# A change to a kernel

A Trainium2 kernel in raw Bass. Each change is traced through the code before it is run; then its result is given, and at the end why.

## The inputs

The reference program's inputs, by name, type and shape:

~~~text
x: float32 [8, 128, 16, 16]
L0_conv_Wq: float32 [128, 128]
L0_conv_bq: float32 [128]
L0_conv_Wk: float32 [128, 128]
L0_conv_bk: float32 [128]
L0_conv_Wv: float32 [128, 128]
L0_conv_bv: float32 [128]
L1_conv_w_in: float32 [256, 128]
L1_conv_b_in: float32 [256]
L1_conv_dw_w: float32 [224, 1, 7, 7]
L1_conv_dw_b: float32 [224]
L1_conv_pw0_w: float32 [64, 32]
L1_conv_pw0_b: float32 [64]
L1_conv_pw1_w: float32 [128, 64]
L1_conv_pw1_b: float32 [128]
L1_conv_w_out: float32 [128, 128]
L1_conv_b_out: float32 [128]
~~~

## The kernel

This version passes the check below.

~~~python
from contextlib import ExitStack
import concourse.bass as bass
from concourse import mybir
F32 = mybir.dt.float32
ALU = mybir.AluOpType
ACT = mybir.ActivationFunctionType
AX_X = mybir.AxisListType.X
C = 128
B, H, W = 8, 16, 16
HW = H * W
NTOK = B * HW
S = 4
GN = 4
K = 7
PAD = K // 2
GC = C // H
PITCH = W + PAD
ROW = 160
BW = B * W
CH = 512
NCH = NTOK // CH
IPC = CH // HW
QUAD = 4
EPS = 1e-5
POOL_CHUNKS = (0, 1)
POOL_RESIDUAL = (2, 3)
ACT_IMAGES = (3, 5, 7)
WARM = (8, 3, 6, 8, 3, 3, 6)
HEAD_QUADS = (1, 2)
ACT_QUAD = 3
COUT = 16
PW0_AFTER = 8
OFF_BLOCK = -1e30
DIMS = (C // 4, C // 2, C)
NGR = [d // GC for d in DIMS]
G0 = [0, NGR[0], NGR[0] + NGR[1]]
NG = sum(NGR)
NQ = NG // QUAD
EARLY = [("wq", C), ("wk", C), ("wv", C), ("ident", C), ("offmask", C), ("blk", GC),
         ("bq", 1), ("bk", 1), ("bv", 1), ("b_inA", 1), ("b_inB", 1), ("pw0_b", 1), ("pw1_b", 1),
         ("b_out", 1), ("eps", 1), ("dw_b", NG)]
LATE = [("w_in", 2 * C), ("pw0", DIMS[1]), ("pw1", C), ("w_out", C)]
def columns(layout):
    at, out = 0, {}
    for name, n in layout:
        out[name] = (at, at + n)
        at += n
    return out, at
E_COL, E_N = columns(EARLY)
L_COL, L_N = columns(LATE)
def build(nc, x, gavg, early, late, taps, out):
    with ExitStack() as ctx:
        def sb(name, shape):
            return ctx.enter_context(nc.sbuf_tensor(name, shape, F32))
        def sem(name):
            return ctx.enter_context(nc.semaphore(name))
        x_sb = sb("x_sb", [C, B, H, W])
        x1 = sb("x1", [C, B, H, W])
        x1n = sb("x1n", [C, B, HW])
        g_sb = sb("g_sb", [C, C])
        e_sb = sb("e_sb", [C, E_N])
        l_sb = sb("l_sb", [C, L_N])
        taps_sb = sb("taps_sb", [C, NG, K, H])
        toep = sb("toep", [C, NG, K, GC, H])
        abcA = sb("abcA", [C, H, ROW])
        abcB = sb("abcB", [C, H, ROW])
        cin = sb("cin", [C, NG, ROW])
        cout = x1n[:, :, :].rearrange("p b n -> p (b n)").rearrange("p (g n) -> p g n", n=BW)
        dw = [sb("dw0", [C, H, BW]),
              x_sb[:, :, :, :].rearrange("p b h w -> p (b h w)").rearrange("p (h n) -> p h n", h=H),
              sb("dw2", [C, H, BW])]
        staged = sb("staged", [C, 2 * IPC, H, W])
        room = [[t[:, :, :].rearrange("p h n -> p (h n)"), 0] for t in (dw[0], dw[2])]
        def tmp(*shape):
            n = 1
            for d in shape:
                n *= d
            r = next(r for r in room if r[1] + n <= NTOK)
            at, r[1] = r[1], r[1] + n
            names = "abc"[:len(shape)]
            dims = {m: d for m, d in zip(names, shape)}
            return r[0][:, at:at + n].rearrange(f"p ({' '.join(names)}) -> p {' '.join(names)}", **dims)
        st = sb("st", [C, B, 6])
        colsum = tmp(B, H, S)
        sums = tmp(2, B, H)
        pairs = tmp(len(POOL_CHUNKS) * IPC, HW // 2)
        dev = sb("dev", [C, B, 2])
        dev2 = sb("dev2", [C, B, 2])
        vpart = sb("vpart", [C, B, 2])
        std = sb("std", [C, B])
        warm = sb("warm", [C, 3])
        a1 = sb("a1", [C, B])
        b1 = sb("b1", [C, B])
        scaled = tmp(2, B, H)
        normed = tmp(2, B, H)
        q_sb = tmp(C)
        k_sb = tmp(C)
        v_sb = tmp(C)
        score = tmp(C)
        nmax = sb("nmax", [C, 1])
        probs = tmp(C)
        rsum = sb("rsum", [C, 1])
        rinv = sb("rinv", [C, 1])
        pnorm = tmp(C)
        pT = tmp(C)
        o_sb = tmp(B, H)
        mdiff = sb("mdiff", [C, B])
        msum = sb("msum", [C, B])
        m2 = sb("m2", [C, B])
        rcen = tmp(B, H)
        rsq = sb("rsq", [C, B])
        within = sb("within", [C, B])
        yrow = tmp(B, H)
        ysum = sb("ysum", [C, B])
        yd = tmp(B, H)
        yd2 = tmp(B, H)
        yq = sb("yq", [C, B])
        v2 = sb("v2", [C, B])
        std2 = sb("std2", [C, B])
        a2 = sb("a2", [C, B])
        b2 = sb("b2", [C, B])
        bank = [ctx.enter_context(nc.psum_tensor(f"bank{i}", [C, CH], F32)) for i in range(8)]
        conv_bank = [bank[4], bank[5], bank[6]]
        psM, psV = bank[6], bank[7]
        psQ, psK, psVt, psS = bank[0], bank[1], bank[2], bank[3]
        psP, psO = bank[4], bank[0]
        unread = bank[5]
        def ecol(name, rows=C):
            a, b = E_COL[name]
            return e_sb[0:rows, a:b]
        def lcol(name, rows=C):
            a, b = L_COL[name]
            return l_sb[0:rows, a:b]
        x_in = [sem(f"x_in{i}") for i in range(NCH)]
        gavg_in, early_in, late_in = sem("gavg_in"), sem("early_in"), sem("late_in")
        taps_in = [sem(f"taps_in{i}") for i in range(3)]
        pairs_done, colsum_pool = sem("pairs_done"), sem("colsum_pool")
        stats_done, mean_ps, vpart_done, var_ps = sem("stats_done"), sem("mean_ps"), sem("vpart_done"), sem("var_ps")
        std_done, std2_done = sem("std_done"), sem("std2_done")
        normed_done, qk_ps, v_ps, q_done, k_done, v_done = (
            sem("normed_done"), sem("qk_ps"), sem("v_ps"), sem("q_done"), sem("k_done"), sem("v_done"))
        score_ps, score_done, exp_done, pnorm_done = sem("score_ps"), sem("score_done"), sem("exp_done"), sem("pnorm_done")
        pT_ps, pT_done, o_ps = sem("pT_ps"), sem("pT_done"), sem("o_ps")
        ysum_done, mean2_ps, v2_done, var2_ps = sem("ysum_done"), sem("mean2_ps"), sem("v2_done"), sem("var2_ps")
        affine_done = sem("affine_done")
        x1n_dve, x1n_act = sem("x1n_dve"), sem("x1n_act")
        inA_ps, inB_ps, inA_done, inB_done = sem("inA_ps"), sem("inB_ps"), sem("inA_done"), sem("inB_done")
        toep_dve, toep_pool, toep_act = sem("toep_dve"), sem("toep_pool"), sem("toep_act")
        o_done, x1_pool, x1_biased, staged_done = sem("o_done"), sem("x1_pool"), sem("x1_biased"), sem("staged_done")
        cin_in = [sem(f"cin_in{g}") for g in range(NG)]
        conv_ps, conv_done = sem("conv_ps"), sem("conv_done")
        dw_in = [sem(f"dw_in{i}") for i in range(3)]
        h0_done, pw0_ps, h1_done, pw1_ps, h2_done, out_ps = (
            sem("h0_done"), sem("pw0_ps"), sem("h1_done"), sem("pw1_ps"), sem("h2_done"), sem("out_ps"))
        y_done = [sem("y_pool"), sem("y_dve")]
        stored = sem("stored")
        dve_step = sem("dve_step")
        pads_done = sem("pads_done")
        x1n_need = []
        for k in range(NCH):
            upto = range((k + 1) * IPC)
            x1n_need.append((len([b for b in upto if b not in ACT_IMAGES]), len([b for b in upto if b in ACT_IMAGES])))
        def inner(t):
            return t[:, :, PAD:PAD + B * PITCH].rearrange("p h (b s) -> p b h s", s=PITCH)[:, :, :, 0:W]
        def pair(t, k):
            return t[:, :, k * IPC * W:(k + 1) * IPC * W]
        def toep_ready(q):
            if q in HEAD_QUADS:
                return toep_pool, HEAD_QUADS.index(q) + 1
            if q == ACT_QUAD:
                return toep_act, 1
            return toep_dve, len([i for i in range(q + 1) if i not in HEAD_QUADS and i != ACT_QUAD])
        block = ctx.enter_context(nc.Block())
        @block.sync
        def _(sp):
            for k in range(NCH):
                sp.dma_start(x_sb[:, k * IPC:(k + 1) * IPC, :, :].rearrange("c b h w -> c b (h w)"),
                             x[k * IPC:(k + 1) * IPC].rearrange("b c h w -> c b (h w)")).then_inc(x_in[k], 16)
            sp.dma_start(e_sb[:, :], early).then_inc(early_in, 16)
            for s in range(3):
                sp.dma_start(taps_sb[:, G0[s]:G0[s] + NGR[s]], taps[:, G0[s]:G0[s] + NGR[s]]).then_inc(taps_in[s], 16)
            sp.dma_start(l_sb[:, :], late).then_inc(late_in, 16)
            sp.wait_ge(pads_done, 1)
            for s, (tile, base, ready) in enumerate(((abcA, DIMS[0], inA_done), (abcA, 2 * DIMS[0], inA_done),
                                                     (abcB, 0, inB_done))):
                sp.wait_ge(ready, NCH)
                for j in range(NGR[s]):
                    g = G0[s] + j
                    sp.dma_start(cin[:, g, :], tile[base + j:base + j + NGR[s] * (GC - 1) + 1:NGR[s], :, :]
                                 ).then_inc(cin_in[g], 16)
            for k in range(NCH):
                sp.wait_ge(y_done[k // 2], k % 2 + 1)
                sp.dma_start(out[k * IPC:(k + 1) * IPC].rearrange("b c h w -> c b (h w)"),
                             x1[:, k * IPC:(k + 1) * IPC, :, :].rearrange("c b h w -> c b (h w)")
                             ).then_inc(stored, 16)
            sp.wait_ge(stored, 16 * NCH)
        @block.gpsimd
        def _(pool):
            for k in POOL_CHUNKS:
                im = slice(k * IPC, (k + 1) * IPC)
                pool.wait_ge(x_in[k], 16)
                xs = x_sb[:, im].rearrange("p b h w -> p (b h w)").rearrange("p (n s) -> p n s", s=2)
                nc.gpsimd.tensor_tensor(pairs[:, im], xs[:, :, 0], xs[:, :, 1], ALU.add).then_inc(pairs_done, 1)
                pool.wait_ge(pairs_done, k + 1)
                ps = pairs[:, im].rearrange("p b n -> p (b n)").rearrange("p (n s) -> p n s", s=2)
                nc.gpsimd.tensor_tensor(colsum[:, im].rearrange("p b h v -> p (b h v)"), ps[:, :, 0], ps[:, :, 1],
                                        ALU.add).then_inc(colsum_pool, 1)
            nc.gpsimd.memset(abcA[:, :, :], 0.0)
            nc.gpsimd.memset(abcB[:, :, :], 0.0).then_inc(pads_done, 1)
            pool.wait_ge(early_in, 16)
            for q in HEAD_QUADS:
                if (q + 1) * QUAD > G0[1]:
                    pool.wait_ge(taps_in[1], 16)
                for c in range(GC):
                    if q == HEAD_QUADS[-1] and c == GC // 2:
                        pool.wait_ge(o_done, 1)
                        for k in POOL_RESIDUAL:
                            im = slice(k * IPC, (k + 1) * IPC)
                            nc.gpsimd.tensor_tensor(
                                x1[:, im].rearrange("p b h w -> p (b h) w"),
                                x_sb[:, im].rearrange("p b h w -> p (b h) w"),
                                o_sb[:, im].rearrange("p b h -> p (b h)").unsqueeze(2).to_broadcast(
                                    [C, IPC * H, W]), ALU.add).then_inc(x1_pool, 1)
                    last = nc.gpsimd.tensor_scalar(
                        toep[:, q * QUAD:(q + 1) * QUAD, :, c, :], taps_sb[:, q * QUAD:(q + 1) * QUAD],
                        ecol("blk")[:, c:c + 1], 1.0, ALU.mult, ALU.mult)
                last.then_inc(toep_pool, 1)
            pool.wait_ge(x1n_dve, B - len(ACT_IMAGES))
            pool.wait_ge(x1n_act, len(ACT_IMAGES))
            pool.wait_ge(x1_pool, len(POOL_RESIDUAL))
            for k in range(NCH):
                im = slice(k * IPC, (k + 1) * IPC)
                nc.gpsimd.tensor_scalar(x1[:, im], x1[:, im], ecol("b_out"), 1.0, ALU.add, ALU.mult
                                        ).then_inc(x1_biased, 1)
            for g in range(G0[2]):
                s = 0 if g < G0[1] else 1
                j = g - G0[s]
                pool.wait_ge(conv_done, g + 1)
                pool.dma_start(dw[s][j:j + NGR[s] * (GC - 1) + 1:NGR[s], :, :], cout[:, g % COUT, :]
                               ).then_inc(dw_in[s], 16)
            pool.wait_ge(x1_biased, NCH)
            for k in range(2):
                im = slice(k * IPC, (k + 1) * IPC)
                pool.wait_ge(staged_done, k + 1)
                nc.gpsimd.tensor_tensor(x1[:, im], x1[:, im], staged[:, im], ALU.add).then_inc(y_done[0], 1)
        @block.scalar
        def _(act):
            act.dma_start(g_sb[:, :], gavg).then_inc(gavg_in, 16)
            act.wait_ge(gavg_in, 16)
            nc.scalar.activation(warm[:, 0:1], g_sb[:, 0:1], ACT.Sqrt)
            act.wait_ge(early_in, 16)
            act.wait_ge(var_ps, 1)
            nc.scalar.activation(std[:, :], psV[:, 0:B], ACT.Sqrt, bias=ecol("eps")).then_inc(std_done, 1)
            nc.scalar.activation(warm[:, 1:2], g_sb[:, 0:1], ACT.Exp)
            act.wait_ge(qk_ps, 1)
            nc.scalar.activation(q_sb[:, :], psQ[:, 0:C], ACT.Identity, bias=ecol("bq")).then_inc(q_done, 1)
            act.wait_ge(v_ps, 1)
            nc.scalar.copy(v_sb[:, :], psVt[:, 0:C]).then_inc(v_done, 1)
            act.wait_ge(score_done, 1)
            nc.scalar.activation(probs[:, :], score[:, :], ACT.Exp, bias=nmax[:, :], accum_out=rsum[:, :]
                                 ).then_inc(exp_done, 1)
            nc.scalar.activation(warm[:, 2:3], g_sb[:, 0:1], ACT.Sqrt)
            act.wait_ge(taps_in[2], 16)
            for c in range(GC):
                ins = nc.scalar.activation(toep[:, ACT_QUAD * QUAD:(ACT_QUAD + 1) * QUAD, :, c, :],
                                           taps_sb[:, ACT_QUAD * QUAD:(ACT_QUAD + 1) * QUAD], ACT.Copy,
                                           scale=ecol("blk")[:, c:c + 1])
            ins.then_inc(toep_act, 1)
            act.wait_ge(var2_ps, 1)
            nc.scalar.activation(std2[:, :], psV[:, 0:B], ACT.Sqrt, bias=ecol("eps"), scale=8.0 / (GN * HW)
                                 ).then_inc(std2_done, 1)
            act.wait_ge(affine_done, 1)
            for b in ACT_IMAGES:
                if b // IPC in POOL_RESIDUAL:
                    act.wait_ge(x1_pool, len(POOL_RESIDUAL))
                nc.scalar.activation(x1n[:, b, :], x1[:, b, :, :].rearrange("p h w -> p (h w)"), ACT.Identity,
                                     bias=b2[:, b:b + 1], scale=a2[:, b:b + 1]).then_inc(x1n_act, 1)
            act.wait_ge(pads_done, 1)
            for k in range(NCH):
                act.wait_ge(inA_ps, k + 1)
                nc.scalar.activation(inner(abcA)[:, k * IPC:(k + 1) * IPC],
                                     bank[k][:, :].rearrange("p (b h w) -> p b h w", b=IPC, h=H),
                                     ACT.Identity, bias=ecol("b_inA")).then_inc(inA_done, 1)
            def send_back(g):
                j = g - G0[2]
                act.wait_ge(conv_done, g + 1)
                act.dma_start(dw[2][j:j + NGR[2] * (GC - 1) + 1:NGR[2], :, :], cout[:, g % COUT, :]
                              ).then_inc(dw_in[2], 16)
            act.wait_ge(inB_ps, NCH)
            for g in range(NG):
                if g >= COUT:
                    s = max(i for i in range(3) if G0[i] <= g - COUT)
                    act.wait_ge(dw_in[s], 16 * NGR[s])
                act.wait_ge(conv_ps, g + 1)
                nc.scalar.activation(cout[:, g % COUT, :], conv_bank[g % 3][:, 0:BW], ACT.Identity,
                                     bias=ecol("dw_b")[:, g:g + 1]).then_inc(conv_done, 1)
                if g >= G0[2]:
                    send_back(g)
            for k in range(2):
                act.wait_ge(out_ps, k + 1)
                nc.scalar.copy(staged[:, k * IPC:(k + 1) * IPC],
                               bank[4 + k][:, :].rearrange("p (h b w) -> p b h w", h=H, b=IPC)
                               ).then_inc(staged_done, 1)
        @block.vector
        def _(dve):
            steps = [0]
            def link(ins):
                steps[0] += 1
                ins.then_inc(dve_step, 1)
                dve.wait_ge(dve_step, steps[0])
            def matrices(q):
                s = max(i for i in range(3) if G0[i] <= q * QUAD)
                dve.wait_ge(taps_in[s], 16)
                for c in range(GC):
                    ins = nc.vector.tensor_scalar(
                        toep[:, q * QUAD:(q + 1) * QUAD, :, c, :], taps_sb[:, q * QUAD:(q + 1) * QUAD],
                        ecol("blk")[:, c:c + 1], None, ALU.mult)
                ins.then_inc(toep_dve, 1)
            for k in range(NCH):
                dve.wait_ge(x_in[k], 16)
                for b in range(k * IPC, (k + 1) * IPC):
                    nc.vector.bn_stats(st[:, b, :], x_sb[:, b, :, :].rearrange("p h w -> p (h w)")
                                       ).then_inc(stats_done, 1)
            def column_sums(k):
                im = slice(k * IPC, (k + 1) * IPC)
                return nc.vector.tensor_reduce(
                    colsum[:, im], x_sb[:, im].rearrange("p b h (v s) -> p b h v s", s=S), AX_X, ALU.add)
            column_sums(2)
            dve.wait_ge(stats_done, B)
            dve.wait_ge(mean_ps, 1)
            link(nc.vector.tensor_tensor(dev[:, :, :], st[:, :, 1:6:3],
                                         psM[:, 0:B].unsqueeze(2).to_broadcast([C, B, 2]), ALU.subtract))
            link(nc.vector.tensor_tensor(dev2[:, :, :], dev[:, :, :], dev[:, :, :], ALU.mult))
            nc.vector.scalar_tensor_tensor(vpart[:, :, :], st[:, :, 2:6:3], 2.0 / HW, dev2[:, :, :],
                                           ALU.mult, ALU.add).then_inc(vpart_done, 1)
            link(column_sums(3))
            dve.wait_ge(colsum_pool, len(POOL_CHUNKS))
            link(nc.vector.tensor_reduce(
                sums[:, 0, :, :], colsum[:, :, :, :].rearrange("p b (u s) v -> p (b u) v s", s=S), AX_X, ALU.add))
            dve.wait_ge(std_done, 1)
            link(nc.vector.reciprocal(a1[:, :], std[:, :]))
            nc.vector.scalar_tensor_tensor(b1[:, :], psM[:, 0:B], -1.0, a1[:, :], ALU.mult, ALU.mult)
            def normalise(half):
                link(nc.vector.tensor_tensor(scaled[:, half, :, :], sums[:, half, :, :],
                                             a1[:, :].unsqueeze(2).to_broadcast([C, B, H]), ALU.mult))
                nc.vector.scalar_tensor_tensor(normed[:, half, :, :], scaled[:, half, :, :], 1.0 / H,
                                               b1[:, :].unsqueeze(2).to_broadcast([C, B, H]),
                                               ALU.mult, ALU.add).then_inc(normed_done, 1)
            normalise(0)
            link(nc.vector.tensor_reduce(sums[:, 1, :, :], colsum[:, :, :, :], AX_X, ALU.add))
            normalise(1)
            dve.wait_ge(early_in, 16)
            link(nc.vector.tensor_tensor(mdiff[:, :], st[:, :, 1], st[:, :, 4], ALU.subtract))
            nc.vector.tensor_tensor(msum[:, :], st[:, :, 1], st[:, :, 4], ALU.add)
            nc.vector.tensor_tensor(m2[:, :], st[:, :, 2], st[:, :, 5], ALU.add)
            dve.wait_ge(qk_ps, 2)
            nc.vector.tensor_scalar(k_sb[:, :], psK[:, 0:C], ecol("bk"), None, ALU.add).then_inc(k_done, 1)
            link(nc.vector.tensor_tensor(mdiff[:, :], mdiff[:, :], mdiff[:, :], ALU.mult))
            link(nc.vector.scalar_tensor_tensor(rcen[:, :, :], msum[:, :].unsqueeze(2).to_broadcast([C, B, H]),
                                                -W / 2.0, sums[:, 1, :, :], ALU.mult, ALU.add))
            dve.wait_ge(score_ps, 1)
            link(nc.vector.scalar_tensor_tensor(score[:, :], psS[:, 0:C], float(C) ** -0.5, ecol("offmask"),
                                                ALU.mult, ALU.add))
            nc.vector.tensor_reduce(nmax[:, :], score[:, :], AX_X, ALU.max, negate=True).then_inc(score_done, 1)
            link(nc.vector.scalar_tensor_tensor(m2[:, :], mdiff[:, :], HW / 4.0, m2[:, :], ALU.mult, ALU.add))
            link(nc.vector.tensor_tensor(rcen[:, :, :], rcen[:, :, :], rcen[:, :, :], ALU.mult))
            link(nc.vector.tensor_reduce(rsq[:, :], rcen[:, :, :], AX_X, ALU.add))
            link(nc.vector.scalar_tensor_tensor(within[:, :], rsq[:, :], -1.0 / W, m2[:, :], ALU.mult, ALU.add))
            nc.vector.tensor_scalar(within[:, :], within[:, :], 0.0, None, ALU.max)
            dve.wait_ge(exp_done, 1)
            link(nc.vector.reciprocal(rinv[:, :], rsum[:, :]))
            nc.vector.tensor_scalar(pnorm[:, :], probs[:, :], rinv[:, :], None, ALU.mult).then_inc(pnorm_done, 1)
            dve.wait_ge(pT_ps, 1)
            nc.vector.tensor_copy(pT[:, :], psP[:, 0:C]).then_inc(pT_done, 1)
            dve.wait_ge(o_ps, 1)
            nc.vector.tensor_scalar(o_sb[:, :, :].rearrange("p b h -> p (b h)"), psO[:, 0:C], ecol("bv"),
                                    float(W), ALU.add, ALU.mult).then_inc(o_done, 1)
            dve.wait_ge(o_done, 1)
            link(nc.vector.scalar_tensor_tensor(yrow[:, :, :], sums[:, 1, :, :], 1.0 / W, o_sb[:, :, :],
                                                ALU.mult, ALU.add))
            nc.vector.tensor_reduce(ysum[:, :], yrow[:, :, :], AX_X, ALU.add).then_inc(ysum_done, 1)
            def residual(k):
                im = slice(k * IPC, (k + 1) * IPC)
                return nc.vector.tensor_tensor(
                    x1[:, im].rearrange("p b h w -> p (b h) w"), x_sb[:, im].rearrange("p b h w -> p (b h) w"),
                    o_sb[:, im].rearrange("p b h -> p (b h)").unsqueeze(2).to_broadcast([C, IPC * H, W]), ALU.add)
            residual(0)
            dve.wait_ge(mean2_ps, 1)
            link(nc.vector.scalar_tensor_tensor(yd[:, :, :], psM[:, 0:B].unsqueeze(2).to_broadcast([C, B, H]),
                                                -8.0 / (GN * H), yrow[:, :, :], ALU.mult, ALU.add))
            link(nc.vector.tensor_tensor(yd2[:, :, :], yd[:, :, :], yd[:, :, :], ALU.mult))
            link(nc.vector.tensor_reduce(yq[:, :], yd2[:, :, :], AX_X, ALU.add))
            nc.vector.scalar_tensor_tensor(v2[:, :], yq[:, :], float(W), within[:, :], ALU.mult, ALU.add
                                           ).then_inc(v2_done, 1)
            link(residual(1))
            dve.wait_ge(std2_done, 1)
            link(nc.vector.reciprocal(a2[:, :], std2[:, :]))
            ins = nc.vector.scalar_tensor_tensor(b2[:, :], psM[:, 0:B], -8.0 / (GN * H), a2[:, :],
                                                 ALU.mult, ALU.mult)
            ins.then_inc(affine_done, 1)
            dve.wait_ge(affine_done, 1)
            for b in range(B):
                if b == POOL_RESIDUAL[0] * IPC:
                    dve.wait_ge(x1_pool, len(POOL_RESIDUAL))
                if b not in ACT_IMAGES:
                    nc.vector.tensor_scalar(x1n[:, b, :], x1[:, b, :, :].rearrange("p h w -> p (h w)"),
                                            a2[:, b:b + 1], b2[:, b:b + 1], ALU.mult, ALU.add
                                            ).then_inc(x1n_dve, 1)
            matrices(0)
            dve.wait_ge(pads_done, 1)
            for k in range(NCH):
                dve.wait_ge(inB_ps, k + 1)
                nc.vector.tensor_scalar(inner(abcB)[:, k * IPC:(k + 1) * IPC],
                                        bank[4 + k][:, :].rearrange(
                                            "p (b h w) -> p b h w", b=IPC, h=H),
                                        ecol("b_inB"), None, ALU.add).then_inc(inB_done, 1)
            matrices(4)
            dve.wait_ge(inA_done, NCH)
            dve.wait_ge(dw_in[0], 16 * NGR[0])
            for k in range(NCH):
                at = pair(dw[0][0:DIMS[0]], k).rearrange("p h (b w) -> p b h w", w=W)
                nc.vector.tensor_tensor(at, inner(abcA)[0:DIMS[0], k * IPC:(k + 1) * IPC], at, ALU.mult
                                        ).then_inc(h0_done, 1)
            matrices(5)
            matrices(6)
            for s, ps_done, bias, done in ((1, pw0_ps, "pw0_b", h1_done), (2, pw1_ps, "pw1_b", h2_done)):
                dve.wait_ge(dw_in[s], 16 * NGR[s])
                for k in range(NCH):
                    at = pair(dw[s][0:DIMS[s]], k)
                    dve.wait_ge(ps_done, k + 1)
                    nc.vector.scalar_tensor_tensor(
                        at, bank[k][0:DIMS[s], :].rearrange("p (h n) -> p h n", h=H), ecol(bias, DIMS[s]), at,
                        ALU.add, ALU.mult).then_inc(done, 1)
            dve.wait_ge(x1_biased, NCH)
            for k in range(2, NCH):
                im = slice(k * IPC, (k + 1) * IPC)
                dve.wait_ge(out_ps, k + 1)
                nc.vector.tensor_tensor(x1[:, im], x1[:, im],
                                        bank[4 + k][:, :].rearrange("p (h b w) -> p b h w", h=H, b=IPC), ALU.add
                                        ).then_inc(y_done[1], 1)
        @block.tensor
        def _(pe):
            mm = nc.tensor.matmul
            gavg = g_sb[:, :]
            def keep_warm(n):
                for _ in range(n):
                    mm(unread[:, 0:C], gavg, gavg, start=True, stop=True)
            pe.wait_ge(gavg_in, 16)
            keep_warm(WARM[0])
            pe.wait_ge(stats_done, B)
            mm(psM[:, 0:B], gavg, st[:, :, 1], start=True, stop=False)
            mm(psM[:, 0:B], gavg, st[:, :, 4], start=False, stop=True).then_inc(mean_ps, 1)
            keep_warm(WARM[1])
            pe.wait_ge(vpart_done, 1)
            mm(psV[:, 0:B], gavg, vpart[:, :, 0], start=True, stop=False)
            mm(psV[:, 0:B], gavg, vpart[:, :, 1], start=False, stop=True).then_inc(var_ps, 1)
            keep_warm(WARM[2])
            pe.wait_ge(early_in, 16)
            pe.wait_ge(normed_done, 1)
            mm(psQ[:, 0:C], ecol("wq"), normed[:, 0, :, :], start=True, stop=True).then_inc(qk_ps, 1)
            mm(psK[:, 0:C], ecol("wk"), normed[:, 0, :, :], start=True, stop=True).then_inc(qk_ps, 1)
            pe.wait_ge(normed_done, 2)
            mm(psVt[:, 0:C], normed[:, 1, :, :], ecol("wv"), start=True, stop=True).then_inc(v_ps, 1)
            pe.wait_ge(q_done, 1)
            pe.wait_ge(k_done, 1)
            mm(psS[:, 0:C], q_sb[:, :], k_sb[:, :], start=True, stop=True).then_inc(score_ps, 1)
            keep_warm(WARM[3])
            pe.wait_ge(pnorm_done, 1)
            nc.tensor.transpose(psP[:, 0:C], pnorm[:, :], ecol("ident")).then_inc(pT_ps, 1)
            pe.wait_ge(pT_done, 1)
            pe.wait_ge(v_done, 1)
            mm(psO[:, 0:C], v_sb[:, :], pT[:, :], start=True, stop=True).then_inc(o_ps, 1)
            keep_warm(WARM[4])
            pe.wait_ge(ysum_done, 1)
            mm(psM[:, 0:B], gavg, ysum[:, :], start=True, stop=True).then_inc(mean2_ps, 1)
            keep_warm(WARM[5])
            pe.wait_ge(v2_done, 1)
            mm(psV[:, 0:B], gavg, v2[:, :], start=True, stop=True).then_inc(var2_ps, 1)
            keep_warm(WARM[6])
            pe.wait_ge(late_in, 16)
            for k in range(NCH):
                pe.wait_ge(x1n_dve, x1n_need[k][0])
                if x1n_need[k][1]:
                    pe.wait_ge(x1n_act, x1n_need[k][1])
                mm(bank[k][:, :], lcol("w_in")[:, 0:C], x1n[:, k * IPC:(k + 1) * IPC, :], start=True, stop=True
                   ).then_inc(inA_ps, 1)
            for k in range(NCH):
                mm(bank[4 + k][:, :], lcol("w_in")[:, C:2 * C], x1n[:, k * IPC:(k + 1) * IPC, :],
                   start=True, stop=True).then_inc(inB_ps, 1)
            for g in range(NG):
                pe.wait_ge(cin_in[g], 16)
                if g % QUAD == 0:
                    pe.wait_ge(*toep_ready(g // QUAD))
                if g < 3:
                    pe.wait_ge(inB_done, g + 1)
                else:
                    pe.wait_ge(conv_done, g - 2)
                for kx in range(K):
                    rows = cin[:, g, 0:ROW - ROW % PITCH].rearrange("p (b s) -> p b s", s=PITCH)
                    src = bass.AP(rows.tensor, rows.offset + kx, [rows.ap[0], [PITCH, B], [1, W]])
                    last = mm(conv_bank[g % 3][:, 0:BW], toep[:, g, kx, :, :], src,
                              start=(kx == 0), stop=(kx == K - 1))
                last.then_inc(conv_ps, 1)
                if g == PW0_AFTER:
                    for k in range(NCH):
                        pe.wait_ge(h0_done, k + 1)
                        mm(bank[k][0:DIMS[1], :], lcol("pw0", DIMS[0]), pair(dw[0], k)[0:DIMS[0]], start=True, stop=True
                           ).then_inc(pw0_ps, 1)
            for k in range(NCH):
                pe.wait_ge(h1_done, k + 1)
                mm(bank[k][:, :], lcol("pw1", DIMS[1]), pair(dw[1], k)[0:DIMS[1]], start=True, stop=True
                   ).then_inc(pw1_ps, 1)
            pe.wait_ge(conv_done, NG)
            for k in range(NCH):
                pe.wait_ge(h2_done, k + 1)
                mm(bank[4 + k][:, :], lcol("w_out"), pair(dw[2], k), start=True, stop=True).then_inc(out_ps, 1)
def kernel(**inputs):
    import numpy as np
    import concourse.bacc as bacc
    from concourse.bass_utils import run_bass_kernel_spmd
    a = {k: np.ascontiguousarray(v) for k, v in inputs.items()}
    L0 = {k[8:]: v for k, v in a.items() if k.startswith("L0_conv_")}
    L1 = {k[8:]: v for k, v in a.items() if k.startswith("L1_conv_")}
    p = np.arange(C)
    same_group = (p[:, None] // GN == p[None, :] // GN)
    same_image = (p[:, None] // H == p[None, :] // H)
    early = np.zeros((C, E_N), np.float32)
    late = np.zeros((C, L_N), np.float32)
    def put(pack, cols, name, block):
        lo, hi = cols[name]
        pack[:block.shape[0], lo:lo + block.shape[1]] = block
    gavg = np.where(same_group, np.float32(1 / 8), np.float32(0))
    put(early, E_COL, "eps", np.full((C, 1), EPS, np.float32))
    put(early, E_COL, "ident", np.eye(C, dtype=np.float32))
    put(early, E_COL, "offmask", np.where(same_image, np.float32(0), np.float32(OFF_BLOCK)))
    put(early, E_COL, "blk", (p[:, None] // H == np.arange(GC)[None, :]).astype(np.float32))
    for name, w in (("wq", L0["Wq"]), ("wk", L0["Wk"]), ("wv", L0["Wv"])):
        put(early, E_COL, name, w.T)
    for name, v in (("bq", L0["bq"]), ("bk", L0["bk"]), ("bv", L0["bv"]), ("b_inA", L1["b_in"][:C]),
                    ("b_inB", L1["b_in"][C:]), ("pw0_b", L1["pw0_b"]), ("pw1_b", L1["pw1_b"]),
                    ("b_out", L1["b_out"])):
        put(early, E_COL, name, v[:, None])
    for name, w in (("w_in", L1["w_in"]), ("pw0", L1["pw0_w"]), ("pw1", L1["pw1_w"]), ("w_out", L1["w_out"])):
        put(late, L_COL, name, w.T)
    lo = E_COL["dw_b"][0]
    for s in range(3):
        first = sum(DIMS[:s])
        per = L1["dw_b"][first:first + DIMS[s]].reshape(GC, NGR[s])
        early[:, lo + G0[s]:lo + G0[s] + NGR[s]] = np.repeat(per, H, axis=0)
    taps = np.zeros((GC, H, NG, K, H), np.float32)
    for s in range(3):
        first = sum(DIMS[:s])
        w = L1["dw_w"][first:first + DIMS[s], 0].reshape(GC, NGR[s], K, K)
        for row_out in range(H):
            for row_in in range(max(0, row_out - PAD), min(H, row_out + PAD + 1)):
                taps[:, row_in, G0[s]:G0[s] + NGR[s], :, row_out] = w[:, :, row_in - row_out + PAD, :]
    taps = taps.reshape(C, NG, K, H)
    arrays = {"x": a["x"], "gavg": gavg, "early": early, "late": late, "taps": taps}
    nc = bacc.Bacc("TRN2", target_bir_lowering=False, num_devices=1)
    args = [nc.dram_tensor(f"in_{n}", v.shape, F32, kind="ExternalInput").ap() for n, v in arrays.items()]
    out = nc.dram_tensor("out_0", (B, C, H, W), F32, kind="ExternalOutput").ap()
    build(nc, *args, out)
    r = run_bass_kernel_spmd(nc, [{f"in_{n}": v for n, v in arrays.items()}], core_ids=[0])
    return r.results[0]["out_0"]
~~~

## The check

Each version is built for the chip and then run in the instruction-level simulator with its race detector on. The run must end, and the outputs must be finite and agree with the reference within bounds. A version can fail by a data race, a semaphore race, a deadlock, NaN or inf, wrong values, a read of memory that it has not written, or a refusal by the build. The simulator fills memory that was never written with NaN and refuses most reads of bytes that still belong to an earlier tile.

## Change 1, to the kernel above

~~~diff
--- before.py
+++ after.py
@@ -27,19 +27,24 @@
 ACT_IMAGES = (3, 5, 7)
 WARM = (8, 3, 6, 8, 3, 3, 6)
 HEAD_QUADS = (1, 2)
-ACT_QUAD = 3
+ACT_QUADS = (3, 5)
 COUT = 16
 PW0_AFTER = 8
+UNITS = 2
+UB = B // UNITS
+SQUARE = PAD + (H + 2 * PAD) * PITCH
 OFF_BLOCK = -1e30
 DIMS = (C // 4, C // 2, C)
-NGR = [d // GC for d in DIMS]
+DVE_CH = 32
+DVE_AT = DIMS[2] - DVE_CH
+NGR = [d // GC for d in (DIMS[0], DIMS[1], DVE_AT)]
 G0 = [0, NGR[0], NGR[0] + NGR[1]]
 NG = sum(NGR)
 NQ = NG // QUAD
 EARLY = [("wq", C), ("wk", C), ("wv", C), ("ident", C), ("offmask", C), ("blk", GC),
          ("bq", 1), ("bk", 1), ("bv", 1), ("b_inA", 1), ("b_inB", 1), ("pw0_b", 1), ("pw1_b", 1),
          ("b_out", 1), ("eps", 1), ("dw_b", NG)]
-LATE = [("w_in", 2 * C), ("pw0", DIMS[1]), ("pw1", C), ("w_out", C)]
+LATE = [("dve_taps", K * K), ("dve_bias", 1), ("w_in", 2 * C), ("pw0", DIMS[1]), ("pw1", C), ("w_out", C)]
 def columns(layout):
     at, out = 0, {}
     for name, n in layout:
@@ -69,6 +74,11 @@
         dw = [sb("dw0", [C, H, BW]),
               x_sb[:, :, :, :].rearrange("p b h w -> p (b h w)").rearrange("p (h n) -> p h n", h=H),
               sb("dw2", [C, H, BW])]
+        abcU = sb("abcU", [C, B, SQUARE])
+        unit = sb("unit", [C, UNITS, SQUARE])
+        acc = sb("acc", [C, UNITS, 2, H, W])
+        dwU = abcU[:, :, :].rearrange("p b n -> p (b n)")[:, 0:NTOK].rearrange(
+            "p (b h w) -> p b h w", b=B, h=H)
         staged = sb("staged", [C, 2 * IPC, H, W])
         room = [[t[:, :, :].rearrange("p h n -> p (h n)"), 0] for t in (dw[0], dw[2])]
         def tmp(*shape):
@@ -146,6 +156,10 @@
         x1n_dve, x1n_act = sem("x1n_dve"), sem("x1n_act")
         inA_ps, inB_ps, inA_done, inB_done = sem("inA_ps"), sem("inB_ps"), sem("inA_done"), sem("inB_done")
         toep_dve, toep_pool, toep_act = sem("toep_dve"), sem("toep_pool"), sem("toep_act")
+        inU_done, unit_in = sem("inU_done"), [sem(f"unit_in{u}") for u in range(UNITS)]
+        tap_step, unit_done = sem("tap_step"), sem("unit_done")
+        unit_back = [sem(f"unit_back{u}") for u in range(UNITS)]
+        moved_pool, moved_dve = sem("moved_pool"), sem("moved_dve")
         o_done, x1_pool, x1_biased, staged_done = sem("o_done"), sem("x1_pool"), sem("x1_biased"), sem("staged_done")
         cin_in = [sem(f"cin_in{g}") for g in range(NG)]
         conv_ps, conv_done = sem("conv_ps"), sem("conv_done")
@@ -167,9 +181,12 @@
         def toep_ready(q):
             if q in HEAD_QUADS:
                 return toep_pool, HEAD_QUADS.index(q) + 1
-            if q == ACT_QUAD:
-                return toep_act, 1
-            return toep_dve, len([i for i in range(q + 1) if i not in HEAD_QUADS and i != ACT_QUAD])
+            if q in ACT_QUADS:
+                return toep_act, ACT_QUADS.index(q) + 1
+            return toep_dve, len([i for i in range(q + 1) if i not in HEAD_QUADS + ACT_QUADS])
+        def move_unit(engine, k, done):
+            at = pair(dw[2][DVE_AT:C], k).rearrange("p h (b w) -> p b h w", w=W)
+            engine.tensor_copy(at, dwU[DVE_AT:C, k * IPC:(k + 1) * IPC]).then_inc(done, 1)
         block = ctx.enter_context(nc.Block())
         @block.sync
         def _(sp):
@@ -188,6 +205,12 @@
                     g = G0[s] + j
                     sp.dma_start(cin[:, g, :], tile[base + j:base + j + NGR[s] * (GC - 1) + 1:NGR[s], :, :]
                                  ).then_inc(cin_in[g], 16)
+            for u in range(UNITS):
+                sp.wait_ge(unit_in[0], 16)
+                sp.wait_ge(unit_in[1], 16)
+                sp.wait_ge(unit_done, u + 1)
+                sp.dma_start(dwU[DVE_AT:C, u * UB:(u + 1) * UB].rearrange("p b h w -> p b (h w)"),
+                             acc[:, u, 0, :, :].rearrange("p h w -> p (h w)")).then_inc(unit_back[u], 16)
             for k in range(NCH):
                 sp.wait_ge(y_done[k // 2], k % 2 + 1)
                 sp.dma_start(out[k * IPC:(k + 1) * IPC].rearrange("b c h w -> c b (h w)"),
@@ -206,7 +229,8 @@
                 nc.gpsimd.tensor_tensor(colsum[:, im].rearrange("p b h v -> p (b h v)"), ps[:, :, 0], ps[:, :, 1],
                                         ALU.add).then_inc(colsum_pool, 1)
             nc.gpsimd.memset(abcA[:, :, :], 0.0)
-            nc.gpsimd.memset(abcB[:, :, :], 0.0).then_inc(pads_done, 1)
+            nc.gpsimd.memset(abcB[:, :, :], 0.0)
+            nc.gpsimd.memset(abcU[:, :, :], 0.0).then_inc(pads_done, 1)
             pool.wait_ge(early_in, 16)
             for q in HEAD_QUADS:
                 if (q + 1) * QUAD > G0[1]:
@@ -238,6 +262,16 @@
                 pool.wait_ge(conv_done, g + 1)
                 pool.dma_start(dw[s][j:j + NGR[s] * (GC - 1) + 1:NGR[s], :, :], cout[:, g % COUT, :]
                                ).then_inc(dw_in[s], 16)
+                if g == G0[1] - 1:
+                    pool.wait_ge(dw_in[0], 16 * NGR[0])
+                    pool.wait_ge(inA_done, NCH)
+                    for k in range(NCH):
+                        at = pair(dw[0][0:DIMS[0]], k).rearrange("p h (b w) -> p b h w", w=W)
+                        nc.gpsimd.tensor_tensor(at, inner(abcA)[0:DIMS[0], k * IPC:(k + 1) * IPC], at, ALU.mult
+                                                ).then_inc(h0_done, 1)
+            pool.wait_ge(unit_back[0], 16)
+            for k in range(NCH // UNITS):
+                move_unit(nc.gpsimd, k, moved_pool)
             pool.wait_ge(x1_biased, NCH)
             for k in range(2):
                 im = slice(k * IPC, (k + 1) * IPC)
@@ -261,11 +295,14 @@
                                  ).then_inc(exp_done, 1)
             nc.scalar.activation(warm[:, 2:3], g_sb[:, 0:1], ACT.Sqrt)
             act.wait_ge(taps_in[2], 16)
+            def matrices(q, c):
+                ins = nc.scalar.activation(toep[:, q * QUAD:(q + 1) * QUAD, :, c, :],
+                                           taps_sb[:, q * QUAD:(q + 1) * QUAD], ACT.Copy,
+                                           scale=ecol("blk")[:, c:c + 1])
+                if c == GC - 1:
+                    ins.then_inc(toep_act, 1)
             for c in range(GC):
-                ins = nc.scalar.activation(toep[:, ACT_QUAD * QUAD:(ACT_QUAD + 1) * QUAD, :, c, :],
-                                           taps_sb[:, ACT_QUAD * QUAD:(ACT_QUAD + 1) * QUAD], ACT.Copy,
-                                           scale=ecol("blk")[:, c:c + 1])
-            ins.then_inc(toep_act, 1)
+                matrices(ACT_QUADS[0], c)
             act.wait_ge(var2_ps, 1)
             nc.scalar.activation(std2[:, :], psV[:, 0:B], ACT.Sqrt, bias=ecol("eps"), scale=8.0 / (GN * HW)
                                  ).then_inc(std2_done, 1)
@@ -281,6 +318,16 @@
                 nc.scalar.activation(inner(abcA)[:, k * IPC:(k + 1) * IPC],
                                      bank[k][:, :].rearrange("p (b h w) -> p b h w", b=IPC, h=H),
                                      ACT.Identity, bias=ecol("b_inA")).then_inc(inA_done, 1)
+            for k in range(NCH):
+                act.wait_ge(inB_ps, k + 1)
+                at = abcU[DVE_AT:C, k * IPC:(k + 1) * IPC, PAD + PAD * PITCH:PAD + (PAD + H) * PITCH]
+                nc.scalar.activation(at.rearrange("p b (h s) -> p b h s", s=PITCH)[:, :, :, 0:W],
+                                     bank[4 + k][DVE_AT:C, :].rearrange("p (b h w) -> p b h w", b=IPC, h=H),
+                                     ACT.Identity, bias=ecol("b_inB")[DVE_AT:C]).then_inc(inU_done, 1)
+                if (k + 1) * IPC % UB == 0:
+                    u = k * IPC // UB
+                    act.wait_ge(inU_done, k + 1)
+                    act.dma_start(unit[:, u, :], abcU[DVE_AT:C, u * UB:(u + 1) * UB, :]).then_inc(unit_in[u], 16)
             def send_back(g):
                 j = g - G0[2]
                 act.wait_ge(conv_done, g + 1)
@@ -296,6 +343,8 @@
                                      bias=ecol("dw_b")[:, g:g + 1]).then_inc(conv_done, 1)
                 if g >= G0[2]:
                     send_back(g)
+                if g < GC:
+                    matrices(ACT_QUADS[1], g)
             for k in range(2):
                 act.wait_ge(out_ps, k + 1)
                 nc.scalar.copy(staged[:, k * IPC:(k + 1) * IPC],
@@ -410,27 +459,49 @@
             dve.wait_ge(pads_done, 1)
             for k in range(NCH):
                 dve.wait_ge(inB_ps, k + 1)
-                nc.vector.tensor_scalar(inner(abcB)[:, k * IPC:(k + 1) * IPC],
-                                        bank[4 + k][:, :].rearrange(
+                nc.vector.tensor_scalar(inner(abcB)[0:DVE_AT, k * IPC:(k + 1) * IPC],
+                                        bank[4 + k][0:DVE_AT, :].rearrange(
                                             "p (b h w) -> p b h w", b=IPC, h=H),
-                                        ecol("b_inB"), None, ALU.add).then_inc(inB_done, 1)
+                                        ecol("b_inB", DVE_AT), None, ALU.add).then_inc(inB_done, 1)
             matrices(4)
-            dve.wait_ge(inA_done, NCH)
-            dve.wait_ge(dw_in[0], 16 * NGR[0])
-            for k in range(NCH):
-                at = pair(dw[0][0:DIMS[0]], k).rearrange("p h (b w) -> p b h w", w=W)
-                nc.vector.tensor_tensor(at, inner(abcA)[0:DIMS[0], k * IPC:(k + 1) * IPC], at, ALU.mult
-                                        ).then_inc(h0_done, 1)
-            matrices(5)
-            matrices(6)
-            for s, ps_done, bias, done in ((1, pw0_ps, "pw0_b", h1_done), (2, pw1_ps, "pw1_b", h2_done)):
-                dve.wait_ge(dw_in[s], 16 * NGR[s])
-                for k in range(NCH):
-                    at = pair(dw[s][0:DIMS[s]], k)
-                    dve.wait_ge(ps_done, k + 1)
-                    nc.vector.scalar_tensor_tensor(
-                        at, bank[k][0:DIMS[s], :].rearrange("p (h n) -> p h n", h=H), ecol(bias, DIMS[s]), at,
-                        ALU.add, ALU.mult).then_inc(done, 1)
+            def convolve(u):
+                dve.wait_ge(unit_in[u], 16)
+                for n in range(K * K):
+                    at = unit[:, u, n // K * PITCH + n % K:n // K * PITCH + n % K + 1]
+                    src = bass.AP(at.tensor, at.offset, [at.ap[0], [PITCH, H], [1, W]])
+                    dst = acc[:, u, n % 2, :, :]
+                    tap = lcol("dve_taps")[:, n:n + 1]
+                    if n == 0:
+                        ins = nc.vector.tensor_scalar(dst, src, tap, lcol("dve_bias"), ALU.mult, ALU.add)
+                    elif n == 1:
+                        ins = nc.vector.tensor_scalar(dst, src, tap, None, ALU.mult)
+                    else:
+                        dve.wait_ge(tap_step, u * K * K + n - 1)
+                        ins = nc.vector.scalar_tensor_tensor(dst, src, tap, dst, ALU.mult, ALU.add)
+                    ins.then_inc(tap_step, 1)
+                dve.wait_ge(tap_step, (u + 1) * K * K)
+                nc.vector.tensor_tensor(acc[:, u, 0, :, :], acc[:, u, 0, :, :], acc[:, u, 1, :, :], ALU.add
+                                        ).then_inc(unit_done, 1)
+            def gate(k, s, ps_done, bias, done):
+                at = pair(dw[s][0:DIMS[s]], k)
+                dve.wait_ge(ps_done, k + 1)
+                nc.vector.scalar_tensor_tensor(
+                    at, bank[k][0:DIMS[s], :].rearrange("p (h n) -> p h n", h=H), ecol(bias, DIMS[s]), at,
+                    ALU.add, ALU.mult).then_inc(done, 1)
+            dve.wait_ge(late_in, 16)
+            convolve(0)
+            dve.wait_ge(dw_in[1], 16 * NGR[1])
+            for k in range(NCH):
+                gate(k, 1, pw0_ps, "pw0_b", h1_done)
+            convolve(1)
+            dve.wait_ge(unit_back[1], 16)
+            for k in range(NCH // UNITS, NCH):
+                move_unit(nc.vector, k, moved_dve)
+            dve.wait_ge(dw_in[2], 16 * NGR[2])
+            dve.wait_ge(moved_pool, NCH // UNITS)
+            dve.wait_ge(moved_dve, NCH // UNITS)
+            for k in range(NCH):
+                gate(k, 2, pw1_ps, "pw1_b", h2_done)
             dve.wait_ge(x1_biased, NCH)
             for k in range(2, NCH):
                 im = slice(k * IPC, (k + 1) * IPC)
@@ -493,6 +564,7 @@
                     pe.wait_ge(*toep_ready(g // QUAD))
                 if g < 3:
                     pe.wait_ge(inB_done, g + 1)
+                    pe.wait_ge(inU_done, g + 1)
                 else:
                     pe.wait_ge(conv_done, g - 2)
                 for kx in range(K):
@@ -545,16 +617,19 @@
     lo = E_COL["dw_b"][0]
     for s in range(3):
         first = sum(DIMS[:s])
-        per = L1["dw_b"][first:first + DIMS[s]].reshape(GC, NGR[s])
+        per = L1["dw_b"][first:first + NGR[s] * GC].reshape(GC, NGR[s])
         early[:, lo + G0[s]:lo + G0[s] + NGR[s]] = np.repeat(per, H, axis=0)
     taps = np.zeros((GC, H, NG, K, H), np.float32)
     for s in range(3):
         first = sum(DIMS[:s])
-        w = L1["dw_w"][first:first + DIMS[s], 0].reshape(GC, NGR[s], K, K)
+        w = L1["dw_w"][first:first + NGR[s] * GC, 0].reshape(GC, NGR[s], K, K)
         for row_out in range(H):
             for row_in in range(max(0, row_out - PAD), min(H, row_out + PAD + 1)):
                 taps[:, row_in, G0[s]:G0[s] + NGR[s], :, row_out] = w[:, :, row_in - row_out + PAD, :]
     taps = taps.reshape(C, NG, K, H)
+    first = sum(DIMS[:2]) + DVE_AT
+    put(late, L_COL, "dve_taps", np.repeat(L1["dw_w"][first:first + DVE_CH, 0].reshape(DVE_CH, K * K), UB, axis=0))
+    put(late, L_COL, "dve_bias", np.repeat(L1["dw_b"][first:first + DVE_CH, None], UB, axis=0))
     arrays = {"x": a["x"], "gavg": gavg, "early": early, "late": late, "taps": taps}
     nc = bacc.Bacc("TRN2", target_bir_lowering=False, num_devices=1)
     args = [nc.dram_tensor(f"in_{n}", v.shape, F32, kind="ExternalInput").ap() for n, v in arrays.items()]
~~~

### Trace

1. The diff, hunk by hunk.
 - Constants: `ACT_QUADS = (3, 5)`, `UNITS` 2, `UB` 4, `SQUARE` = 3 + 22*19 = 421, `DVE_AT` 96. `NGR` becomes [4, 8, 12], `G0` [0, 4, 12], `NG` 24, `NQ` 6. `LATE` gains 50 columns.
 - Buffers: `abcU`, `unit`, `acc`, and `dwU`, an alias of the first 2048 elements of `abcU`.
 - Semaphores: `inU_done`, `unit_in`, `tap_step`, `unit_done`, `unit_back`, `moved_pool`, `moved_dve`. `toep_ready` is altered and `move_unit` is new.
 - Sync: two DMAs from `acc` to `dwU`.
 - Pool: memset of `abcU`, the `h0_done` products, and moves for k = 0, 1.
 - Scalar: `matrices(q, c)`, the `inU_done` activations, two DMAs into `unit`, and quad 5 inside the conv loop.
 - Vector: `abcB` on 96 partitions, `convolve`, `gate`, and moves for k = 2, 3; quads 5 and 6 and the h0 block are gone.
 - Tensor: one more wait for g < 3. Host: bias, taps and the two new packs.

2. Does the space hold? In bytes per partition: `x_sb`, `x1`, `x1n` 24576; `g_sb` 512; `e_sb` 681*4 = 2724; `l_sb` 626*4 = 2504; `taps_sb` 10752; `toep` 86016; `abcA` and `abcB` 20480; `cin` 15360; `dw0` and `dw2` 16384; `staged` 4096; `abcU` 13472; `unit` 3368; `acc` 4096. That is 204340, plus about 1000 of small tensors, so about 205300. The Trainium skill's SBUF page gives about 208 KiB usable, 212992 bytes. Over 7 KiB is left.

3. Group indexing with 12 groups in stage 2. The slice `tile[base + j:base + j + NGR[s] * (GC - 1) + 1:NGR[s]` with j = 0 takes partitions 0, 12, ..., 84; j = 11 takes 11, ..., 95. Exactly rows 0..95 are read, and DVE now writes `inner(abcB)[0:DVE_AT` on those rows. `send_back` writes the same rows of `dw[2]`. On the host, `reshape(GC, NGR[s])` of 96 rows gives channel c*12+j, which matches. Rows 96..127 of `dw[2]` must come from `move_unit`.

4. Toeplitz quads. g = 0, 4, 8, 12, 16, 20 need quads 0..5: DVE 1, Pool 1, Pool 2, ACT 1, DVE 2 (`matrices(0)`, `matrices(4)`), ACT 2. ACT raises its second count at c = 7, after conv g = 7, while PE needs it at g = 20. Quad 5 covers taps 20..23, loaded under `taps_in[2]`, already awaited by ACT. No cycle.

5. Filling `abcU`. Pool zeroes it in the memset that carries `pads_done`. Are the two memsets before it complete then? By the GPSIMD page, each core runs its shares in turn and an instruction completes only when all eight cores are done, so the third completion covers the first two. ACT waited on `pads_done` before its inA loop. Its output is columns 60..363 of partitions 96..127, 304 = 16*19, with the first 16 of each 19 written. Input row r, column c sits at 3 + (3+r)*19 + c.

6. Are `bank[4 + k]` reads by two engines a conflict? DVE reads partitions 0..95 and ACT 96..127. The PSUM page of the Trainium skill reports that accesses to different quadrants of one bank run clean, and the split falls at a quadrant boundary. PE rewrites bank 4 at g = 0 after `inB_done` 1 and `inU_done` 1, bank 5 at 2, bank 6 at 3. Bank 7 is next written by `out_ps` for k = 3, after `conv_done` 24 (ACT is past its read) and `h2_done` 4 (DVE is past its read).

7. The DMA into `unit`. At k = 1, ACT waits `inU_done` 2 and issues u = 0; at k = 3 it waits 4 and issues u = 1. Source [32, 4, 421], destination [128, 421], in element order: partition = channel*4 + image. `np.repeat(..., UB, axis=0)` gives taps and bias in that order. The element-order reshaping is of the kind used for `cin`. All 421 columns of all partitions are written, pads included.

8. `convolve`. Tap n = 7*ky + kx reads (h+ky)*19 + kx + w, which by step 5 is input row h+ky-3, column w+kx-3. A negative column falls in the previous row's three pads. The largest index is 21*19 + 21 = 420, inside 421. Host taps flatten ky first. DVE waits `late_in` before reading `l_sb`, and two fp32 pointer scalars share a dtype.

9. `tap_step`. For u = 0, n = 2 waits for 1: tap 0 done. n = 25 waits for 24: taps 0..23 done, including tap 23, the last writer of slot 1. n = 48 waits for 47: tap 46 done. The add waits for 49. For u = 1, n = 2 waits for 50, meaning 49 plus tap 0. Only DVE increments, and its queue is strict FIFO, so the counts name fixed instructions. Tap n-1 still in flight uses the other slot. `scalar_tensor_tensor` has both tensors at partition 0.

10. Could the return DMA into `dwU` destroy input still to be fetched? `dwU` images 0..3 cover elements 0..1023 of `abcU`, and images 4..7 reach 2047, crossing into the second unit's source. SP waits both `unit_in[0]` and `unit_in[1]` at 16 before its first write, so both sources have been read. `unit_done` 1 and 2 give the finished sums. This closes it.

11. `move_unit`. Pool waits `unit_back[0]` and moves k = 0, 1 (images 0..3); DVE waits `unit_back[1]` and moves k = 2, 3. Both views are [32, 2, 16, 16], three free dims, starting at partition 96, SBUF only. The old temporaries in `dw[2]` are done: DVE awaited `exp_done` and `o_ps`, Pool awaited `x1_pool`, and `unit_back` follows DVE's later work. Gate 2 waits `dw_in[2]` 192, `moved_pool` 2 and `moved_dve` 2, so every row is present and the same-engine read is guarded.

12. The h0 products moved to Pool. After g = 3 it waits `dw_in[0]` 64 and `inA_done` 4; `abcA` and `dw[0]` are SBUF. PE at g = 8 waits `h0_done`; Pool needs only conv 0..3. The `inA_done` wait also orders ACT's reads of banks 0..3 before pw0 overwrites them. The waits deleted from DVE guarded only the deleted block.

13. Cycles at the end? `cout` slots: g = 16..19 wait `dw_in[0]` 64, g = 20..23 wait `dw_in[1]` 128, both fed by Pool from conv 0..11. DVE's gate 1 needs `dw_in[1]` and `pw0_ps`, neither needing `convolve(1)`. SP reaches its unit waits after all `cin` DMAs, and the y waits come later. Pool waits on `unit_back[0]` only after its last dw DMA. `convolve(0)` needs `unit_in[0]`, from ACT before its conv loop. Every wait has an earlier producer.

14. Weighing. No fault was met in order, indexing, space or legality. The riskiest new access is the write to `dwU` over `abcU`, closed by `sp.wait_ge(unit_in[1], 16)`; next is the two-engine read of one bank, closed by the quadrant split. The forecast is a pass.

Verdict before the run: it passes the check (chance of passing: 88 in 100).

### Result

The version passed the check.

## Why change 1 passed

A near version failed with a data race:

~~~text
RaceCondition: Serialization hazard (Pool instruction with Q7 core 6 writing SBUF partitions 96-111 then Pool instruction with Q7 core 0 writing SBUF partitions 96-111): the earlier instruction is Pool instruction #11 and engine Pool is only synchronized with Pool instructions through #8 when the current instruction issues; two Q7 cores both reading, or both writing, the same 16 SBUF partitions at the same time can corrupt data and hang the Pool engine (seen on trn2 hardware). Make the Pool engine wait for the earlier instruction's completion before it issues the current one.
Earlier instruction:
I-117 :  PL Memset out=[dt.float32@abcB_set:[[2560, 128], [1, 2560]]] mode=Const constant=0 
[cut]
~~~

From that version to this one:

~~~diff
--- before.py
+++ after.py
@@ -231,5 +231,5 @@
             nc.gpsimd.memset(abcA[:, :, :], 0.0)
             nc.gpsimd.memset(abcB[:, :, :], 0.0)
-            nc.gpsimd.memset(abcU[DVE_AT:C, :, :], 0.0).then_inc(pads_done, 1)
+            nc.gpsimd.memset(abcU[:, :, :], 0.0).then_inc(pads_done, 1)
             pool.wait_ge(early_in, 16)
             for q in HEAD_QUADS:
~~~

The easiest place to break was Pool's run of memsets: `memset(abcA[:, :, :], 0.0)`, `memset(abcB[:, :, :], 0.0)` and the new `memset(abcU[:, :, :], 0.0)`, with no wait between them. Only rows 96 to 127 of `abcU` are used, so clearing `abcU[DVE_AT:C, :, :]` would zero every needed byte. The near version did that and was refused.

The rule comes from the message and the settled fact: Q7 cores are counted from the operand's start partition, and two of them may not both write the same 16 SBUF partitions unordered. With start 96, core 0 writes partitions 96-111, while the earlier `abcB_set` memset has core 6 there. The message gives Pool synchronized only through #8, and the earlier instruction is #11.

The full-width line makes core 6 serve 96-111 in both memsets. Each core takes its shares in turn, as the GPSIMD page describes, so no two cores meet. The same start also matches the `toep` writes that follow, the first of which wait only for loads.

`move_unit` on Pool also starts at partition 96. `pool.wait_ge(unit_back[0], 16)` and the earlier `dw_in[0]` wait stand before it. Neither names `x1_biased`, and what the checker credits is not shown.

The trace in hindsight. The forecast was right. Step 5 came nearest: it asked whether the memsets complete and used "each core runs its shares in turn", which is sound for that question. It never tested the start partition, the fact on which the near version failed. Step 11 likewise noted "starting at partition 96" for the Pool moves without asking which cores serve those rows; the pass settles that doubt for the checker only, and a chip was not run. Recounted and agreeing: 204340 bytes, index 420, columns 60 to 363, `tap_step` 49 and 50.

To carry over. When a Pool instruction is added on a partition slice that does not start at 0, check whether a neighbouring Pool instruction with another start touches the same 16 partitions, and which wait orders the two.
